# Re-timing of the first routing pass, its expert counts and the token scatters inside the attention loop

A Trainium2 kernel in raw Bass, reviewed for correctness before it was run.

## The reference

~~~python
import numpy as np
import jax
import jax.numpy as jnp
def _softmax(x, axis=-1):
    return jax.nn.softmax(x, axis=axis)
def _gelu(x):
    return jax.nn.gelu(x, approximate=True)
def _silu(x):
    return jax.nn.silu(x)
def _sigmoid(x):
    return jax.nn.sigmoid(x)
def _layernorm(x, axis=-1, eps=1e-05):
    m = jnp.mean(x, axis=axis, keepdims=True)
    v = jnp.var(x, axis=axis, keepdims=True)
    return (x - m) / jnp.sqrt(v + eps)
def _scatter_add(tgt, idx, src, axis=0):
    return tgt.at[idx].add(src)
def _segment_sum(src, seg, n):
    return jax.ops.segment_sum(src, seg, n)
kernel_name = 'mk_seq_preln_d1_jaxref_r8_15c86d'
def setup_inputs(seed: int=0):
    np.random.seed(seed)
    _w = jnp.asarray
    def _L0_attn_setup():
        import jax, jax.numpy as jnp
        import numpy as np
        DIM = 128
        DIM_INNER = 192
        BATCH = 4
        SEQ = 512
        def log_g(x):
            return jnp.where(x >= 0, jnp.log(jax.nn.relu(x) + 0.5), -jax.nn.softplus(-x))
        def associative_scan_log(log_coeffs, log_values):
            a_star = jnp.cumsum(log_coeffs, axis=1)
            log_h0_plus_b = jax.lax.cumlogsumexp(log_values - a_star, axis=1)
            return a_star + log_h0_plus_b
        def _reference_tuple_inner(x, W_hg, b_hg, W_out, b_out, h0):
            seq_len = x.shape[1]
            hg = jnp.einsum('bsd,ed->bse', x, W_hg) + b_hg
            hidden, gate = jnp.split(hg, 2, axis=-1)
            log_coeffs = -jax.nn.softplus(gate)
            log_z = -jax.nn.softplus(-gate)
            log_values = log_z + log_g(hidden)
            prev_log_hidden = jnp.broadcast_to(log_g(h0)[None, None, :], (x.shape[0], 1, h0.shape[0]))
            log_values = jnp.concatenate([prev_log_hidden, log_values], axis=1)
            log_coeffs = jnp.pad(log_coeffs, ((0, 0), (1, 0), (0, 0)))
            log_out = associative_scan_log(log_coeffs, log_values)
            out = jnp.exp(log_out[:, -seq_len:])
            next_hidden = out[:, -1:]
            next_log_hidden = log_out[:, -1:]
            y = jnp.einsum('bsd,ed->bse', out, W_out) + b_out
            return (y, next_hidden, next_log_hidden)
        key = jax.random.key(seed)
        ks = jax.random.split(key, 6)
        s_in = 1.0 / np.sqrt(DIM)
        s_out = 1.0 / np.sqrt(DIM_INNER)
        return {'x': jax.random.normal(ks[0], (BATCH, SEQ, DIM), jnp.float32), 'W_hg': jax.random.normal(ks[1], (2 * DIM_INNER, DIM), jnp.float32) * s_in, 'b_hg': jnp.zeros((2 * DIM_INNER,), jnp.float32), 'W_out': jax.random.normal(ks[2], (DIM, DIM_INNER), jnp.float32) * s_out, 'b_out': jnp.zeros((DIM,), jnp.float32), 'h0': jax.random.normal(ks[3], (DIM_INNER,), jnp.float32)}
    _L0_attn_in = _L0_attn_setup()
    def _L0_ffn_setup():
        import jax, jax.numpy as jnp
        import numpy as np
        B, S, D, H, E, F, K = (2, 128, 128, 16, 8, 512, 2)
        EPS = 1e-05
        def _layernorm(x, g, b):
            mu = jnp.mean(x, axis=-1, keepdims=True)
            var = jnp.mean(jnp.square(x - mu), axis=-1, keepdims=True)
            return (x - mu) * jax.lax.rsqrt(var + EPS) * g + b
        key = jax.random.key(seed)
        ks = jax.random.split(key, 12)
        w = lambda k, shape: jax.random.normal(k, shape, dtype=jnp.float32) * 0.02
        return {'x': jax.random.normal(ks[0], (B, S, D), dtype=jnp.float32), 'ln1_g': jnp.ones((D,), jnp.float32), 'ln1_b': jnp.zeros((D,), jnp.float32), 'ln2_g': jnp.ones((D,), jnp.float32), 'ln2_b': jnp.zeros((D,), jnp.float32), 'Wq': w(ks[1], (D, D)), 'Wk': w(ks[2], (D, D)), 'Wv': w(ks[3], (D, D)), 'Wo': w(ks[4], (D, D)), 'Wg': w(ks[5], (D, E)), 'W1': w(ks[6], (E, D, F)), 'b1': jnp.zeros((E, F), jnp.float32), 'W2': w(ks[7], (E, F, D)), 'b2': jnp.zeros((E, D), jnp.float32)}
    _L0_ffn_in = _L0_ffn_setup()
    _d = {'L0_attn_x': _L0_attn_in['x'], 'L0_attn_W_hg': _L0_attn_in['W_hg'], 'L0_attn_b_hg': _L0_attn_in['b_hg'], 'L0_attn_W_out': _L0_attn_in['W_out'], 'L0_attn_b_out': _L0_attn_in['b_out'], 'L0_attn_h0': _L0_attn_in['h0'], 'L0_ffn_ln1_g': _L0_ffn_in['ln1_g'], 'L0_ffn_ln1_b': _L0_ffn_in['ln1_b'], 'L0_ffn_ln2_g': _L0_ffn_in['ln2_g'], 'L0_ffn_ln2_b': _L0_ffn_in['ln2_b'], 'L0_ffn_Wq': _L0_ffn_in['Wq'], 'L0_ffn_Wk': _L0_ffn_in['Wk'], 'L0_ffn_Wv': _L0_ffn_in['Wv'], 'L0_ffn_Wo': _L0_ffn_in['Wo'], 'L0_ffn_Wg': _L0_ffn_in['Wg'], 'L0_ffn_W1': _L0_ffn_in['W1'], 'L0_ffn_b1': _L0_ffn_in['b1'], 'L0_ffn_W2': _L0_ffn_in['W2'], 'L0_ffn_b2': _L0_ffn_in['b2']}
    _x0 = _d['L0_attn_x']
    _d['L0_attn_x'] = jax.random.normal(jax.random.fold_in(jax.random.key(seed), 1), (32, 256, 128), dtype=_x0.dtype)
    del _x0
    return _d
def reference(L0_attn_x, L0_attn_W_hg, L0_attn_b_hg, L0_attn_W_out, L0_attn_b_out, L0_attn_h0, L0_ffn_ln1_g, L0_ffn_ln1_b, L0_ffn_ln2_g, L0_ffn_ln2_b, L0_ffn_Wq, L0_ffn_Wk, L0_ffn_Wv, L0_ffn_Wo, L0_ffn_Wg, L0_ffn_W1, L0_ffn_b1, L0_ffn_W2, L0_ffn_b2):
    def _L0_attn_ref(x, W_hg, b_hg, W_out, b_out, h0):
        import jax, jax.numpy as jnp
        import numpy as np
        DIM = 128
        DIM_INNER = 192
        BATCH = 4
        SEQ = 512
        def log_g(x):
            return jnp.where(x >= 0, jnp.log(jax.nn.relu(x) + 0.5), -jax.nn.softplus(-x))
        def associative_scan_log(log_coeffs, log_values):
            a_star = jnp.cumsum(log_coeffs, axis=1)
            log_h0_plus_b = jax.lax.cumlogsumexp(log_values - a_star, axis=1)
            return a_star + log_h0_plus_b
        def _reference_tuple_inner(x, W_hg, b_hg, W_out, b_out, h0):
            seq_len = x.shape[1]
            hg = jnp.einsum('bsd,ed->bse', x, W_hg) + b_hg
            hidden, gate = jnp.split(hg, 2, axis=-1)
            log_coeffs = -jax.nn.softplus(gate)
            log_z = -jax.nn.softplus(-gate)
            log_values = log_z + log_g(hidden)
            prev_log_hidden = jnp.broadcast_to(log_g(h0)[None, None, :], (x.shape[0], 1, h0.shape[0]))
            log_values = jnp.concatenate([prev_log_hidden, log_values], axis=1)
            log_coeffs = jnp.pad(log_coeffs, ((0, 0), (1, 0), (0, 0)))
            log_out = associative_scan_log(log_coeffs, log_values)
            out = jnp.exp(log_out[:, -seq_len:])
            next_hidden = out[:, -1:]
            next_log_hidden = log_out[:, -1:]
            y = jnp.einsum('bsd,ed->bse', out, W_out) + b_out
            return (y, next_hidden, next_log_hidden)
        return _reference_tuple_inner(x, W_hg, b_hg, W_out, b_out, h0)[0]
    def _L0_ffn_ref(x, ln1_g, ln1_b, ln2_g, ln2_b, Wq, Wk, Wv, Wo, Wg, W1, b1, W2, b2):
        import jax, jax.numpy as jnp
        import numpy as np
        B, S, D, H, E, F, K = (2, 128, 128, 16, 8, 512, 2)
        EPS = 1e-05
        def _layernorm(x, g, b):
            mu = jnp.mean(x, axis=-1, keepdims=True)
            var = jnp.mean(jnp.square(x - mu), axis=-1, keepdims=True)
            return (x - mu) * jax.lax.rsqrt(var + EPS) * g + b
        Bb, Ss, Dd = x.shape
        Dh = Dd // H
        h = _layernorm(x, ln1_g, ln1_b)
        q = (h @ Wq).reshape(Bb, Ss, H, Dh)
        k = (h @ Wk).reshape(Bb, Ss, H, Dh)
        v = (h @ Wv).reshape(Bb, Ss, H, Dh)
        scores = jnp.einsum('bqhd,bkhd->bhqk', q, k) / jnp.sqrt(jnp.float32(Dh))
        attn = jax.nn.softmax(scores, axis=-1)
        ctx = jnp.einsum('bhqk,bkhd->bqhd', attn, v).reshape(Bb, Ss, Dd)
        x = x + ctx @ Wo
        m = _layernorm(x, ln2_g, ln2_b)
        xt = m.reshape(-1, Dd)
        T = xt.shape[0]
        probs = jax.nn.softmax(xt @ Wg, axis=-1)
        wts, idx = jax.lax.top_k(probs, K)
        wts = wts / jnp.sum(wts, axis=-1, keepdims=True)
        h1 = jax.nn.gelu(jnp.einsum('td,edf->etf', xt, W1) + b1[:, None, :])
        ye = jnp.einsum('etf,efd->etd', h1, W2) + b2[:, None, :]
        sel = ye[idx, jnp.arange(T)[:, None], :]
        moe_out = jnp.sum(wts[..., None] * sel, axis=1).reshape(Bb, Ss, Dd)
        return x + moe_out
    x = L0_attn_x
    x = x + _L0_attn_ref(_layernorm(x, axis=-1), L0_attn_W_hg, L0_attn_b_hg, L0_attn_W_out, L0_attn_b_out, L0_attn_h0)
    x = x + _L0_ffn_ref(_layernorm(x, axis=-1), L0_ffn_ln1_g, L0_ffn_ln1_b, L0_ffn_ln2_g, L0_ffn_ln2_b, L0_ffn_Wq, L0_ffn_Wk, L0_ffn_Wv, L0_ffn_Wo, L0_ffn_Wg, L0_ffn_W1, L0_ffn_b1, L0_ffn_W2, L0_ffn_b2)
    return x
_drawn_inputs = setup_inputs
def setup_inputs(seed=0):
    import zlib
    import numpy as np
    out = dict(_drawn_inputs(seed))
    spreads = {'L0_attn_b_hg': (0.0, 0.1),
     'L0_attn_b_out': (0.0, 0.1),
     'L0_ffn_ln1_g': (1.0, 0.6),
     'L0_ffn_ln1_b': (0.0, 0.8),
     'L0_ffn_ln2_g': (1.0, 0.6),
     'L0_ffn_ln2_b': (0.0, 0.8),
     'L0_ffn_b1': (0.0, 0.8),
     'L0_ffn_b2': (0.0, 0.28)}
    factors = {'L0_attn_h0': 3.165,
     'L0_ffn_Wq': 8.0,
     'L0_ffn_Wk': 8.0,
     'L0_ffn_Wv': 3.4,
     'L0_ffn_Wo': 3.972,
     'L0_ffn_W1': 3.478,
     'L0_ffn_W2': 3.185}
    for name, (base, spread) in spreads.items():
        noise = np.random.default_rng([zlib.crc32(name.encode()), seed]).standard_normal(out[name].shape)
        drawn = base * np.exp(spread * noise) if base else spread * noise
        out[name] = jnp.asarray(drawn.astype(out[name].dtype))
    for name, factor in factors.items():
        out[name] = (out[name] * factor).astype(out[name].dtype)
    return out
~~~

## The kernel before

This version passed the check below.

Parts that the change does not touch are left out, as marked.

~~~python
from contextlib import ExitStack
import numpy as np
import concourse.bass as bass
from concourse import mybir
ALU = mybir.AluOpType
ACT = mybir.ActivationFunctionType
AX = mybir.AxisListType
F32 = mybir.dt.float32
F16 = mybir.dt.float16
I32 = mybir.dt.int32
U32 = mybir.dt.uint32
P = 128
D = 128
NB, SL = 32, 256
T = NB * SL
NT = T // P
NG = NT // 4
NO = NT // 8
DI = 192
HC = DI // 2
HK = 64
NCH = DI // HK
H, DH = 16, 8
NE, F = 8, 512
FC = F // P
BS = 256
SEQ0 = [0, 12, 24, NB]
NP = len(SEQ0) - 1
# ... lines 29 to 33 left out
NBLK = BLK0[-1]
HN = TILE0[1]
TAB0 = [0, 2 * SEQ0[1] * SL // BS - (NE - 1)] + BLK0[2:]
NTAB = max(t1 - t0 for t0, t1 in zip(TAB0, TAB0[1:]))
NCLEAR = -(-NBLK * BS // 512)
EPS = 1e-5
MUL = 32.0
BIG = 3.0e38
C_ID = 0
C_TRI = C_ID + P
C_KEY = C_TRI + P
C_END = C_KEY + NE
def constants():
# ... lines 47 to 52 left out
    edge[:, :, 1, :] = MUL
    return c, edge.reshape(4, -1), blocks
def layer_kernel(nc, x, w_hg, b_hg, w_out, b_out, h0, g1, be1, g2, be2, wq, wk, wv, wo, wg, w1, b1,
                 w2, b2, const, const_sel, const_blk, out):
    x_tok = x.rearrange("b (m p) d -> p (b m) d", p=P)
    out_tok = out.rearrange("b (m p) d -> p (b m) d", p=P)
    xs = nc.dram_tensor("expert_in", (NBLK * BS, 2 * D), F16, kind="Internal").ap()
    ys = nc.dram_tensor("expert_out", (NBLK * BS, D), F32, kind="Internal").ap()
    hl_dram = nc.dram_tensor("qk_parts", (NB, P, 4, SL), F16, kind="Internal").ap()
    ctx = ExitStack()
    with ctx:
        def sb(name, shape, dt=F32):
            return ctx.enter_context(nc.sbuf_tensor(name, shape, dt))
        def sem(name):
            return ctx.enter_context(nc.semaphore(name))
        bank = [ctx.enter_context(nc.psum_tensor(f"bank{k}", [P, 512], F32)) for k in range(8)]
# ... lines 69 to 72 left out
        X = sb("X", [P, NT, D])
        HT = sb("HT", [P, T])
        HTS = HT[:, :].bitcast(F16).rearrange("p (c t) -> p c t", c=2)
        MH = HT[:, :].rearrange("p (n d) -> p n d", d=D)
        V32 = MH
        MHL = HT[:, :].bitcast(F16).rearrange("p (n d) -> p n d", d=2 * D)
        Z = sb("Z", [P, NT, D])
# ... lines 80 to 101 left out
        QK = [sb(f"QK{s}", [P, 4, 2, SL], F16) for s in range(4)]
        VA = [sb(f"VA{s}", [P, 16, 64]) for s in range(2)]
        arena = sb("arena", [P, 8640])
        at = [0]
        def view(n, dt=F32):
# ... lines 107 to 109 left out
            assert at[0] <= 8640
            return v if dt == F32 else v.bitcast(dt)
        at[0] = 6976
        whg = view(2 * 2 * DI, F16).rearrange("p (a c) -> p a c", a=2)
# ... lines 114 to 118 left out
        def gate_view(k, s):
            return zflat[:, (3 * k + s) * 512:(3 * k + s + 1) * 512]
        zg, ag, sh, gv = ([gate_view(k, s) for s in range(3)] for k in range(4))
        whg_in = zflat[:, 6144:6144 + 2 * DI]
# ... lines 123 to 131 left out
        PT = [view(512) for _ in range(8)]
        CT = view(512).rearrange("p (a t) -> p a t", a=2)
# ... lines 134 to 136 left out
        CN = view(2 * D).rearrange("p (t d) -> p t d", t=2)
        CNT = view(SL)
# ... lines 139 to 141 left out
        MT = view(512)
        lgs = [view((t1 - t0) * NE) for t0, t1 in zip(TILE0, TILE0[1:])]
        key, oh1, oh2, l2, cum = (view(HN * NE) for _ in range(5))
        by_token = [view(HN) for _ in range(9)]
# ... lines 146 to 159 left out
        XT = [view(2 * BS, F16).rearrange("p (c t) -> p c t", c=2) for _ in range(4)]
        G32 = [view(FC * BS) for _ in range(2)]
        GH, GL = ([QK[s][:, 2 * k:2 * k + 2, :, :].rearrange("p a b t -> p (a b t)") for s in range(4)]
                  for k in range(2))
        YB = [view(2 * D).rearrange("p (h d) -> p h d", h=2) for _ in range(2)]
# ... lines 165 to 237 left out
        wo_done = sem("wo_done")
        x3_ready = sem("x3_ready")
        wst_in = [sem(f"wst_in{k}") for k in range(2)]
        wsplit = sem("wsplit")
# ... lines 242 to 246 left out
        xh5 = sem("xh5")
        norm_last = sem("norm_last")
        rs_last = sem("rs_last")
        lg_read = sem("lg_read")
        cnt_read = sem("cnt_read")
        xh5a = sem("xh5a")
        xh5d = sem("xh5d")
        tp5 = sem("tp5")
        mt_ready = sem("mt_ready")
        mh_ready = sem("mh_ready")
        base_ready = sem("base_ready")
        lg_done = sem("lg_done")
        tot_ready = sem("tot_ready")
        cnt_sum = sem("cnt_sum")
        dif_ready = sem("dif_ready")
        exp6 = sem("exp6")
        idx_ready = sem("idx_ready")
        tab_ready = sem("tab_ready")
        route_done = sem("route_done")
        scattered = [sem(f"scattered{k}") for k in range(NP)]
        xt_in = [sem(f"xt_in{k}") for k in range(4)]
        x7_ready = sem("x7_ready")
        hi5_ready = sem("hi5_ready")
        b1_done = sem("b1_done")
        b1_added = sem("b1_added")
        w1_own = sem("w1_own")
        id_ready = sem("id_ready")
        up_done = sem("up_done")
        gelu_done = sem("gelu_done")
        gl_ready = sem("gl_ready")
        down_done = sem("down_done")
        yb_ready = sem("yb_ready")
        yb_out = [sem(f"yb_out{k}") for k in range(2)]
        gat_in = [sem(f"gat_in{k}") for k in range(1 + NG - GRP0[1])]
        comb = sem("comb")
        o_out = [sem(f"o_out{k}") for k in range(2)]
        den_ready = sem("den_ready")
        gh_own = sem("gh_own")
        gh_act = sem("gh_act")
        cmb_own = sem("cmb_own")
        NPAR = 24
        ROUTE = [q + 4 for q in SEQ0[1:]]
        ROUTE0 = ROUTE[0]
        LAST = NO - 1
        def stats_at(b):
            return (b - 5) // 4 if b >= 5 and (b - 5) % 4 == 0 and (b - 5) // 4 < LAST else None
        def group_at(b):
            j, g = divmod(b, 4)
            return 2 * j + g if b >= 0 and g < 2 and j < LAST else None
        LEAD = 26
        def flat(ap):
            return ap.rearrange("p a d -> p (a d)")
        def tiles(buf, i):
            return buf[:, 4 * i:4 * i + 4, :]
        def octet(buf, j):
            return buf[:, 8 * j:8 * j + 8, :]
        def used(eng, sem_, n):
            if not isinstance(n, int) or n >= 1:
                eng.wait_ge(sem_, n)
        def part_of(tile):
            return sum(tile >= t for t in TILE0[1:-1])
        def blocks(eng, first, body, next_part=None):
            begin = TAB0[1] // 4 - 1 if next_part else 1
            for b in range(first, 4 * begin):
                if next_part and b == TAB0[1] - 7:
                    next_part(1)
                body(b, b % 4)
            end = NBLK // 4 - 2
            cuts = [(TAB0[2] - 7) // 4] if next_part else []
            for p, (r0, r1) in enumerate(zip([begin] + cuts, cuts + [end])):
                if p:
                    next_part(2)
                with eng.Fori(r0, r1) as r:
                    for q in range(4):
                        body(4 * r + q, q)
            for b in range(4 * end, NBLK):
                body(b, b % 4)
        def exists(b):
            return not isinstance(b, int) or 0 <= b < NBLK
        block = ctx.enter_context(nc.Block())
        @block.sync
        def _(sp):
            def load_x(j):
                sp.dma_start(octet(X, j), x_tok[:, 8 * j:8 * j + 8, :]).then_inc(x_in[j], 16)
            def par(dst, src):
# ... lines 332 to 436 left out
        def _(pool):
# ... lines 438 to 442 left out
            def scaled(dst, src, j, n, t):
                return nc.gpsimd.tensor_scalar(dst, src, rr[j % 2][:, n, t:t + 1], nmr[j % 2][:, n, t:t + 1],
                                               ALU.mult, ALU.add)
            def power1(j):
# ... lines 447 to 570 left out
            def moments5(j):
                T_, S_ = nc.gpsimd.tensor_tensor, nc.gpsimd.tensor_scalar
                pool.wait_ge(st5, j + 1)
                if j:
                    pool.wait_ge(xh5, 2 * j)
                small5(T_, ssum[:, :], mom[:, :, 1], mom[:, :, 4], ALU.add)
                small5(T_, sdif[:, :], mom[:, :, 1], mom[:, :, 4], ALU.subtract)
                small5(T_, sm2[:, :], mom[:, :, 2], mom[:, :, 5], ALU.add)
                pool.wait_ge(ln5_own, 7 * j + 3)
                small5(S_, mean[0][:, :], ssum[:, :], 0.5, 0.0, ALU.mult, ALU.add)
                small5(T_, sq[:, :], sdif[:, :], sdif[:, :], ALU.mult)
                pool.wait_ge(ln5_own, 7 * j + 5)
                small5(S_, sq[:, :], sq[:, :], D / 4.0, 0.0, ALU.mult, ALU.add)
                pool.wait_ge(ln5_own, 7 * j + 6)
                small5(T_, sq[:, :], sm2[:, :], sq[:, :], ALU.add)
                pool.wait_ge(ln5_own, 7 * j + 7)
                S_(vv[0][:, 0, :], sq[:, :], 1.0 / D, EPS, ALU.mult, ALU.add).then_inc(norm5, 1)
                pool.wait_ge(norm5, j + 1)
                T_(rr[0][:, 0, :], vv[0][:, 0, :], mhalf[:, 0, :], ALU.pow).then_inc(rs5, 1)
            def normed5(j, g):
                pool.wait_ge(rs5, j + 1)
                if j >= 2:
                    pool.wait_ge(tp5, 2 * j - 2)
                    pool.wait_ge(mh_ready, j - 1)
                for t in range(4 * g, 4 * g + 4):
                    last = nc.gpsimd.tensor_scalar(xh[j % 2][:, t, :], Z[:, 8 * j + t, :], mean[0][:, t:t + 1],
                                                   rr[0][:, 0, t:t + 1], ALU.subtract, ALU.mult)
                last.then_inc(xh5, 1)
            def hi5(j):
                pool.wait_ge(va_ready, 2 * (4 * j + 4))
                pool.wait_ge(xh5, 2 * j + 2)
                nc.gpsimd.tensor_copy(octet(MHL, j)[:, :, 0:D], xh[j % 2][:, :, :]).then_inc(hi5_ready, 1)
            def lo5(j):
                pool.wait_ge(hi5_ready, j + 1)
                nc.gpsimd.tensor_tensor(octet(MHL, j)[:, :, D:2 * D], xh[j % 2][:, :, :], octet(MHL, j)[:, :, 0:D],
                                        ALU.subtract).then_inc(mh_ready, 1)
            def base(j):
                nc.gpsimd.tensor_tensor(octet(X, j), octet(X, j), octet(Z, j), ALU.add).then_inc(base_ready, 1)
            def scatter(n, k):
                pool.indirect_dma_start(xs, bass.IndirectOffsetOnAxis(idx[:, k, n:n + 1], 0),
                                        MHL[:, n, :], None).then_inc(scattered[part_of(n)], 16)
            def scatter_step(i):
                return 16 * (ROUTE0 + 4) + i * 12 // 5
            sent = [0]
            def scatter_due(before):
                i = sent[0]
                if i < 2 * HN and scatter_step(i) < before:
                    if i == 0:
                        pool.wait_ge(mh_ready, OCT0[1])
                        pool.wait_ge(idx_ready, 1)
                    pool.wait_ge(st_done, min(scatter_step(i), 16 * NB - 1) + 1)
                    scatter(i // 2, i % 2)
                    sent[0] += 1
                    return True
                return False
            for b in range(2, NB + 1):
                if b < NB:
                    expand(b)
                if b - 2 < 2 * NE:
                    split_weight(b - 2)
                j, phase = divmod(b - 6, 4)
                due = 16 * b + 5
                if 0 <= j < LAST and phase == 0:
                    moments5(j)
                    scatter_due(due)
                    normed5(j, 0)
                    scatter_due(due)
                    normed5(j, 1)
                if 0 <= j < LAST and phase == 1:
                    hi5(j)
                    scatter_due(due)
                    lo5(j)
                if 0 <= j < LAST and phase == 2:
                    base(j)
                while scatter_due(due):
                    pass
            while scatter_due(32 * NB):
                pass
            for n in range(HN, NT):
                if n == HN + 8:
                    pool.wait_ge(norm_last, 1)
                    nc.gpsimd.tensor_tensor(rr[1][:, 0, :], vv[1][:, 0, :], mhalf[:, 0, :], ALU.pow)\
                        .then_inc(rs_last, 1)
                if n == HN + 12:
                    lo5(LAST)
# ... lines 656 to 661 left out
            pool.wait_ge(base_ready, NO)
            for p in range(NP):
                pool.wait_ge(scattered[p], 32 * (TILE0[p + 1] - TILE0[p]))
            for part in range(NP):
                for s in range(2):
                    pool.wait_ge(yb_out[s], 16 * ((BLK0[part + 1] + 1 - s) // 2))
# ... lines 668 to 674 left out
        def _(act):
            def copy(dst, src):
                return nc.scalar.activation(dst, src, ACT.Copy)
            def normed1(j):
                act.wait_ge(nmr1, j + 1)
# ... lines 680 to 705 left out
            def gates(u):
                s, c, k = u % 3, u % NCH, u % 2
                H_, G_ = bank[2 * k][:, :], bank[2 * k + 1][:, :]
# ... lines 709 to 747 left out
                if i >= 1:
                    parts3(i - 1)
            def exp_step(t):
                act.wait_ge(st_done, t + 1)
                if t >= 8:
                    act.wait_ge(pv_done, t // 4 - 1)
                nc.scalar.activation(PT[t % 8], bank[3 + t % 2][:, :], ACT.Exp, scale=DH ** -0.5)\
                    .then_inc(exp_done, 1)
            def max_evac(n):
                act.wait_ge(nmt_done, n + 1)
                if n >= 2:
                    act.wait_ge(nmt_in[(n - 2) % 4], 16 * ((n - 2) // 4 + 1))
                nc.scalar.activation(nmt[n % 2], bank[7][0:H, 0:SL], ACT.Copy, scale=1.0 / MUL)\
                    .then_inc(nmt_ready, 1)
            def ctx_evac(b):
                act.wait_ge(pv_done, 4 * b + 4)
                if b:
                    act.wait_ge(ctt_done, b)
                copy(CT, bank[5][:, :].rearrange("p (a t) -> p a t", a=2)).then_inc(ct_ready, 1)
            def cnt_evac(b):
                act.wait_ge(cnt_done, b + 1)
                nc.scalar.activation(CNT, bank[6][:, 0:SL], ACT.Identity, bias=bqkv[:, 2:3]).then_inc(cnt_ready, 1)
            def mt_evac(k):
                act.wait_ge(tp5, k + 1)
                if k:
                    act.wait_ge(lg_done, k)
                nc.scalar.activation(MT, bank[6][:, :], ACT.Identity, bias=aff[:, 3:4], scale=aff[:, 2:3])\
                    .then_inc(mt_ready, 1)
            def exp_gate(part):
                act.wait_ge(dif_ready, part + 1)
                n = TILE0[part + 1] - TILE0[part]
                nc.scalar.activation(w_2[:, 0:n], dif[:, 0:n], ACT.Exp).then_inc(exp6, 1)
            for s in range(2):
                act.wait_ge(hl_out[s], 16 * NG // 2)
            max_evac(0)
            for b in range(NB + 1):
                for c in range(16):
                    if b < NB:
                        exp_step(16 * b + c)
                    if c == 0 and group_at(b - 7) is not None:
                        mt_evac(group_at(b - 7))
                    for part in range(NP - 1):
                        if c == 2 and b == ROUTE[part] + 2:
                            exp_gate(part)
                    if b > 0 and c == 3:
                        ctx_evac(b - 1)
                    if b + 1 < NB and c == 9:
                        max_evac(b + 1)
                    if b > 0 and c == 10:
                        cnt_evac(b - 1)
            act.wait_ge(nmr5, 1)
            act.wait_ge(tp5, 2 * LAST - 2)
            act.wait_ge(mh_ready, LAST - 1)
            for t in range(4):
                last = nc.scalar.activation(xh[LAST % 2][:, t, :], Z[:, 8 * LAST + t, :], ACT.Identity,
                                            bias=nmr[1][:, 0, t:t + 1], scale=rr[1][:, 0, t:t + 1])
            last.then_inc(xh5a, 1)
            for g in range(2):
                act.wait_ge(tp5, 2 * LAST + g + 1)
                nc.scalar.activation(MT_last[g], bank[g][:, :], ACT.Identity, bias=aff[:, 3:4], scale=aff[:, 2:3])\
                    .then_inc(mt_ready, 1)
            act.wait_ge(xh5a, 1)
            act.wait_ge(xh5d, 1)
            copy(octet(MHL, LAST)[:, :, 0:D], xh[LAST % 2][:, :, :]).then_inc(hi5_ready, 1)
            exp_gate(NP - 1)
            act.wait_ge(tab_ready, 1)
            def gelu(b, q):
                s = q % 2
                e = act.value_load(blke[0:1, bass.ds(b, 1)], min_val=0, max_val=NE - 1)
                act.wait_ge(up_done, b + 1)
                used(act, gl_ready, b - 1)
                for c in range(FC):
                    last = nc.scalar.activation(G32[s][:, BS * c:BS * c + BS],
                                                bank[2 + 2 * s + c // 2][:, BS * (c % 2):BS * (c % 2) + BS],
                                                ACT.Gelu_apprx_tanh, bias=b1s[:, bass.ds(e * FC + c, 1)])
                last.then_inc(gelu_done, 1)
                used(act, down_done, b - 3)
                act.wait_ge(gelu_done, b + 1)
                copy(GH[q][:, 0:2 * BS], G32[s][:, 0:2 * BS]).then_inc(gh_act, 1)
            def experts(b, q):
                if exists(b + 2):
                    gelu(b + 2, (q + 2) % 4)
            blocks(act, -2, experts, next_part=lambda p: act.wait_ge(tab_ready, p + 1))
        @block.vector
        def _(dve):
            V = nc.vector
# ... lines 834 to 988 left out
            def ctx_add(b):
                dve.wait_ge(wo_done, b + 1)
                z2 = Z[:, 2 * b:2 * b + 2, :]
                V.tensor_tensor(z2, bank[7][:, 0:2 * D].rearrange("p (n d) -> p n d", d=D), z2, ALU.add)\
                    .then_inc(x3_ready, 1)
            def stat5(j, t):
                if t == 0:
                    dve.wait_ge(x3_ready, 4 * j + 4)
                    if j:
                        dve.wait_ge(norm5, j)
# ... lines 999 to 1010 left out
            def by_tile(v):
                return v.rearrange("p (n e) -> p n e", e=NE)
            def by_expert(v):
                return v.rearrange("p (e n) -> p e n", e=NE)
            def route(part):
                nt, nb = TILE0[part + 1] - TILE0[part], TAB0[part + 1] - TAB0[part]
# ... lines 1017 to 1021 left out
                of_blocks = slice(TAB0[part], TAB0[part + 1])
                sums = bank[4][:, 0:2 * NE] if part == NP - 1 else bank[7][:, 320:320 + 2 * NE]
                def over_e(v):
                    return v[:, :, None].broadcast_to([P, nt, NE])
                keys = cst[:, None, C_KEY:C_KEY + NE].broadcast_to([P, nt, NE])
                if part < NP - 1:
                    dve.wait_ge(lg_read, GRP0[part + 1])
                dve.wait_ge(ones_ready, 1)
# ... lines 1030 to 1054 left out
                dve.wait_ge(cnt_sum, part + 1)
                V.tensor_copy(cnts, sums).then_inc(cnt_read, 1)
                dve.wait_ge(cnt_read, part + 1)
                yield
                number, before = cnts[:, 0:NE], cnts[:, NE:2 * NE]
# ... lines 1060 to 1081 left out
                yield
                start = (0.0, endb[:, 2 * NE - 1:2 * NE], float(BLK0[NP - 1]))[part]
                step(V.tensor_tensor_scan(ends, ones[:, 0:ns], nblk[:, 0:ns], start, ALU.mult, ALU.add))
                yield
# ... lines 1086 to 1095 left out
                yield
                if part < NP - 1:
                    if part == 0:
                        step(V.tensor_scalar(rows, ends, float(BS), None, ALU.mult))
# ... lines 1100 to 1126 left out
                yield
                ends = (endb[0:1, 0:NE], endb[0:1, :], endl[0:1, :])[part]
                ne = 3 * NE if part == 1 else NE
                past = blkc[:, 0:nb * ne].rearrange("p (b e) -> p b e", e=ne)
                step(V.tensor_tensor(past, blkn[:, of_blocks, None].broadcast_to([1, nb, ne]),
                                     ends[:, None, :].broadcast_to([1, nb, ne]), ALU.is_ge))
                yield
                step(V.tensor_reduce(blkf[:, 0:nb], past, AX.X, ALU.add))
                yield
                if part == 1:
                    step(V.tensor_copy(blki[:, 0:nb], blkf[:, 0:nb]))
                    yield
                    V.tensor_scalar(blke[:, of_blocks], blki[:, 0:nb], NE - 1, None, ALU.bitwise_and)\
                        .then_inc(tab_ready, 1)
                else:
                    V.tensor_scalar(blke[:, of_blocks], blkf[:, 0:nb], float(NE - 1), None, ALU.min)\
                        .then_inc(tab_ready, 1)
                yield
                dve.wait_ge(exp6, part + 1)
                step(V.tensor_scalar(w_1, w_2, 1.0, None, ALU.add))
                yield
                step(V.reciprocal(wts[:, 0, of_tiles], w_1))
                yield
                V.tensor_tensor(wts[:, 1, of_tiles], w_2, wts[:, 0, of_tiles], ALU.mult).then_inc(route_done, 1)
                for done in (idx_ready, tab_ready, route_done):
                    dve.wait_ge(done, part + 1)
                yield
            routes = [route(part) for part in range(NP - 1)]
            for u in range(LEAD):
                max_chunk(u)
            for b in range(NB + 1):
                for c in range(16):
                    if 16 * b + c + LEAD < 16 * NB:
                        max_chunk(16 * b + c + LEAD)
                    if stats_at(b) is not None and c < 8:
                        stat5(stats_at(b), c)
                    if c == 5 and 2 <= b < 2 + NE:
                        if group_at(b - 7) is not None:
                            dve.wait_ge(lg_done, group_at(b - 7) + 1)
                        b1_add(b - 2)
                    if c == 6 and group_at(b - 7) is not None:
                        read_logits(group_at(b - 7))
                    for r0, rest in zip(ROUTE, routes):
                        if 16 * r0 + 6 <= 16 * b + c < 16 * r0 + 22 or 16 * r0 + 37 <= 16 * b + c < 16 * r0 + 78:
                            next(rest, None)
                            if 16 * b + c + LEAD >= 16 * NB:
                                next(rest, None)
                    if b > 0 and c == 6:
                        ctx_norm(b - 1)
                    if b > 0 and c == 13:
                        ctx_add(b - 1)
            for rest in routes:
                for _ in rest:
                    pass
            s = LAST % 2
            dve.wait_ge(x3_ready, NB)
            dve.wait_ge(norm5, LAST)
            stats(LAST, Z)
            moments(LAST, norm_last)
            dve.wait_ge(rs_last, 1)
            V.scalar_tensor_tensor(nmr[s][:, 0, :], mean[s][:, :], -1.0, rr[s][:, 0, :], ALU.mult, ALU.mult)\
                .then_inc(nmr5, 1)
            dve.wait_ge(tp5, 2 * LAST - 2)
            dve.wait_ge(mh_ready, LAST - 1)
            for t in range(4, 8):
                last = V.tensor_scalar(xh[s][:, t, :], Z[:, 8 * LAST + t, :], mean[s][:, t:t + 1],
                                       rr[s][:, 0, t:t + 1], ALU.subtract, ALU.mult)
            last.then_inc(xh5d, 1)
            dve.wait_ge(lg_done, 2 * NO)
            step(V.tensor_copy(lgs[NP - 1][:, -8 * NE:], bank[2][:, 0:8 * NE]))
            dve.wait_ge(lg_read, 2 * LAST)
            for _ in route(NP - 1):
                pass
            def split(b, q):
                dve.wait_ge(gelu_done, b + 1)
                used(dve, down_done, b - 3)
                V.tensor_copy(GH[q][:, 2 * BS:], G32[q % 2][:, 2 * BS:]).then_inc(gh_own, 1)
                dve.wait_ge(gh_act, b + 1)
                dve.wait_ge(gh_own, b + 1)
                V.tensor_tensor(GL[q], G32[q % 2], GH[q], ALU.subtract).then_inc(gl_ready, 1)
            def y_out(b, s):
                e = dve.value_load(blke[0:1, bass.ds(b, 1)], min_val=0, max_val=NE - 1)
                dve.wait_ge(down_done, b + 1)
                used(dve, yb_out[s], 8 * (b - s))
                parts = bank[6 + s][:, :].rearrange("p (h k d) -> p h k d", h=2, k=2)
# ... lines 1212 to 1243 left out
        def _(pe):
            def mm(dst, lhsT, rhs, start=True, stop=True):
                return nc.tensor.matmul(dst, lhsT, rhs, start=start, stop=stop)
            def transposes(bk, src, t0):
                for t in range(4):
                    last = nc.tensor.transpose(bk[:, P * t:P * t + P], src[:, t0 + t, :], ident)
                return last
            pe.wait_ge(const_in, 16)
            for j in range(NO):
# ... lines 1253 to 1335 left out
            def st_half(t, kt):
                n, g, j = t // 16, t // 4 % 4, t % 4
                k = QK[n % 4][32 * j:32 * j + 32, g, :, :]
                return mm(bank[3 + t % 2][:, SL * kt:SL * kt + SL], k[:, 1, P * kt:P * kt + P], k[:, 0, :])
            def s_half(u, qt):
                n, g, j = u // 16, u // 4 % 4, u % 4
                k = QK[n % 4][32 * j:32 * j + 31, g, :, :]
                return mm(bank[u % 3][:, SL * qt:SL * qt + SL], k[:, 0, P * qt:P * qt + P], k[:, 1, :])
            def st_waits(t):
                if t % 16 == 0:
# ... lines 1346 to 1385 left out
            def max_t(n):
                pe.wait_ge(max_done, 16 * n + 16)
                if n > 0:
                    pe.wait_ge(nmt_ready, n)
                    pe.wait_ge(x3_ready, max(n - 2, 0))
                for qt in range(2):
                    last = mm(bank[7][0:H, P * qt:P * qt + P], nmax[n % 2][:, qt, :], ident)
                last.then_inc(nmt_done, 1)
            def b1_shift(k, half):
                if half == 0:
                    pe.wait_ge(wst_in[k % 2], 16 * (k // 2 + 1))
                    pe.wait_ge(x3_ready, k + 1)
                for c in range(FC // 2 * half, FC // 2 * half + FC // 2):
                    last = mm(bank[7][:, 256 + FC * k + c:256 + FC * k + c + 1], wst[k % 2][:, P * c:P * c + P],
# ... lines 1400 to 1412 left out
                pe.wait_ge(cn_ready, b + 1)
                for qt in range(2):
                    last = nc.tensor.transpose(bank[6][:, P * qt:P * qt + P], CN[:, qt, :], ident)
                last.then_inc(cnt_done, 1)
            def ctx_o(b, more):
                pe.wait_ge(cnt_ready, b + 1)
                if more:
                    pe.wait_ge(nmt_ready, b + 3)
                for qt in range(2):
                    last = mm(bank[7][:, P * qt:P * qt + P], CNT[:, P * qt:P * qt + P], wos[:, :])
                last.then_inc(wo_done, 1)
            def tp5_group(k):
                j, g = divmod(k, 2)
                pe.wait_ge(xh5, k + 1)
                transposes(bank[6], xh[j % 2], 4 * g).then_inc(tp5, 1)
            def logits(k, dst, mt, tiles=range(4)):
                if tiles[0] == 0:
                    pe.wait_ge(mt_ready, k + 1)
                for t in tiles:
                    last = mm(dst[:, NE * t:NE * t + NE], mt[:, P * t:P * t + P], wgs[:, :])
                if tiles[-1] == 3:
                    last.then_inc(lg_done, 1)
            def counts(part, dst):
                pe.wait_ge(tot_ready, part + 1)
                mm(dst[:, 0:NE], ones[:, 0:P], tot)
                mm(dst[:, NE:2 * NE], cst[:, C_TRI:C_TRI + P], tot).then_inc(cnt_sum, 1)
            pe.wait_ge(lo_ready, NG - 1)
            pe.wait_ge(v3_ready, NG - 1)
            for u in range(LEAD):
                scores(0, u, False, True)
                if u == 17:
                    max_t(0)
            pe.wait_ge(lo_ready, NG)
            pe.wait_ge(v3_ready, NG)
            for t in range(16 * NB + 16):
                b, c = t // 16, t % 16
                if b < NB:
                    scores(t, t + LEAD, True, t + LEAD < 16 * NB)
                if c % 4 == 2 and 6 <= t < 16 * NB + 6:
                    pv((t - 6) // 4)
                if c < 2 and 2 <= b < 2 + NE:
                    b1_shift(b - 2, c)
                if c in (3, 4) and group_at(b - 7) is not None:
                    pe.wait_ge(x3_ready, b - 1)
                    pe.wait_ge(lg_read, group_at(b - 7))
                    logits(group_at(b - 7), bank[7][:, 288:288 + 4 * NE], MT, range(2 * c - 6, 2 * c - 4))
                for part in range(NP - 1):
                    if c == 3 and b == ROUTE[part] + 2:
                        pe.wait_ge(x3_ready, b - 1)
                        counts(part, bank[7][:, 320:320 + 2 * NE])
                if b > 0 and c == 5:
                    if group_at(b - 7) is not None:
                        pe.wait_ge(mt_ready, group_at(b - 7) + 1)
                    ctx_t(b - 1)
                if b + 1 < NB and c == 8:
                    if 2 <= b < 2 + NE:
                        pe.wait_ge(b1_added, b - 1)
                    if group_at(b - 7) is not None:
                        pe.wait_ge(lg_read, group_at(b - 7) + 1)
                    if b - 2 in ROUTE:
                        pe.wait_ge(cnt_read, ROUTE.index(b - 2) + 1)
                    max_t(b + 1)
                if b > 0 and c == 9:
                    ctx_n(b - 1)
                if b > 0 and c == 12:
                    ctx_o(b - 1, b + 1 < NB)
                if c == 13 and group_at(b - 6) is not None:
                    tp5_group(group_at(b - 6))
            pe.wait_ge(x3_ready, NB)
            pe.wait_ge(xh5a, 1)
            transposes(bank[0], xh[LAST % 2], 0).then_inc(tp5, 1)
            pe.wait_ge(xh5d, 1)
            transposes(bank[1], xh[LAST % 2], 4).then_inc(tp5, 1)
            for g in range(2):
                logits(2 * LAST + g, bank[2][:, 4 * NE * g:4 * NE * g + 4 * NE], MT_last[g])
            counts(NP - 1, bank[4][:, 0:2 * NE])
            pe.wait_ge(tab_ready, 1)
            pe.wait_ge(cnt_read, NP)
            pe.wait_ge(wsplit, 4 * NE)
            def expert_of(b):
                return pe.value_load(blke[0:1, bass.ds(b, 1)], min_val=0, max_val=NE - 1)
            def up_part(w, e, c):
                return w[:, bass.ds(e, 1), P * c:P * c + P].rearrange("p a f -> p (a f)")
            def up(b, q, e):
                for c in range(FC):
                    dst = bank[2 + 2 * (q % 2) + c // 2][:, BS * (c % 2):BS * (c % 2) + BS]
                    mm(dst, up_part(w1h, e, c), XT[q][:, 0, :], stop=False)
                    yield
                    mm(dst, up_part(w1h, e, c), XT[q][:, 1, :], start=False, stop=False)
                    yield
                    last = mm(dst, up_part(w1l, e, c), XT[q][:, 0, :], start=False)
                    if c < FC - 1:
                        yield
                last.then_inc(up_done, 1)
                yield
            def down(b, q, e):
                for h in range(2):
                    dst = bank[6 + q % 2][:, 2 * P * h:2 * P * h + 2 * P]
                    for c in range(FC):
                        x = slice(BS * c + P * h, BS * c + P * h + P)
                        w = w2p[:, bass.ds(e, 1), c, :, :].rearrange("p a k d -> p (a k d)")
                        mm(dst, GH[q][:, x], w, start=c == 0, stop=False)
                        yield
                        w = w2p[:, bass.ds(e, 1), c, 0, :].rearrange("p a d -> p (a d)")
                        last = mm(dst[:, 0:P], GL[q][:, x], w, start=False, stop=c == FC - 1)
                        if h == 0 or c < FC - 1:
                            yield
                last.then_inc(down_done, 1)
                yield
            known = {}
            def experts(b):
# ... lines 1524 to 1536 left out
                for turn in range(12):
                    for _ in zip(range(1), ups):
                        pass
                    for _ in zip(range(1 + turn % 2), downs):
                        pass
                    if turn == 4 and exists(b + 4):
                        if b + 4 in TAB0:
                            pe.wait_ge(tab_ready, TAB0.index(b + 4) + 1)
                        known[b + 4] = expert_of(b + 4)
            for b in range(-3, NBLK):
                experts(b)
def kernel(**inputs):
# ... lines 1549 to 1578 left out
    args = [nc.dram_tensor(k, v.shape, mybir.dt.from_np(v.dtype), kind="ExternalInput").ap()
            for k, v in arrays.items()]
    args.append(nc.dram_tensor("out", (NB, SL, D), F32, kind="ExternalOutput").ap())
    layer_kernel(nc, *args)
    return run_bass_kernel_spmd(nc, [arrays], core_ids=[0]).results[0]["out"]
~~~

## The change

The first part's expert routing is spread over more sequences of the attention loop, so that its vector steps no longer bunch up beside the softmax work. Sixteen steps before the count matmul go four to a sequence over sequences 16 to 19, the count moves to sequence 20 through `COUNT`, and the remaining steps follow at four and then six per sequence. The first part's scatters start later, at `SEND0`, and run two loop steps apart. The counts are issued ahead of the logits, because sequence 20 also carries a logits group in the same PSUM bank.

~~~diff
--- before.py
+++ after.py
@@ -285,9 +285,10 @@
         gh_act = sem("gh_act")
         cmb_own = sem("cmb_own")
         NPAR = 24
         ROUTE = [q + 4 for q in SEQ0[1:]]
-        ROUTE0 = ROUTE[0]
+        COUNT = [ROUTE[0] + 4, ROUTE[1] + 2]
+        SEND0 = ROUTE[0] + 9
         LAST = NO - 1
         def stats_at(b):
             return (b - 5) // 4 if b >= 5 and (b - 5) % 4 == 0 and (b - 5) // 4 < LAST else None
         def group_at(b):
@@ -609,9 +610,9 @@
             def scatter(n, k):
                 pool.indirect_dma_start(xs, bass.IndirectOffsetOnAxis(idx[:, k, n:n + 1], 0),
                                         MHL[:, n, :], None).then_inc(scattered[part_of(n)], 16)
             def scatter_step(i):
-                return 16 * (ROUTE0 + 4) + i * 12 // 5
+                return 16 * SEND0 + 2 * i
             sent = [0]
             def scatter_due(before):
                 i = sent[0]
                 if i < 2 * HN and scatter_step(i) < before:
@@ -786,9 +787,9 @@
                         exp_step(16 * b + c)
                     if c == 0 and group_at(b - 7) is not None:
                         mt_evac(group_at(b - 7))
                     for part in range(NP - 1):
-                        if c == 2 and b == ROUTE[part] + 2:
+                        if c == 2 and b == COUNT[part]:
                             exp_gate(part)
                     if b > 0 and c == 3:
                         ctx_evac(b - 1)
                     if b + 1 < NB and c == 9:
@@ -1165,9 +1166,13 @@
                             dve.wait_ge(lg_done, group_at(b - 7) + 1)
                         b1_add(b - 2)
                     if c == 6 and group_at(b - 7) is not None:
                         read_logits(group_at(b - 7))
-                    for r0, rest in zip(ROUTE, routes):
+                    if ROUTE[0] <= b < COUNT[0] and c in (1, 3, 10, 12):
+                        next(routes[0])
+                    if b == COUNT[0] and c in (6, 9, 11, 15) or b > COUNT[0] and c in (1, 3, 7, 9, 11, 15):
+                        next(routes[0], None)
+                    for r0, rest in zip(ROUTE[1:], routes[1:]):
                         if 16 * r0 + 6 <= 16 * b + c < 16 * r0 + 22 or 16 * r0 + 37 <= 16 * b + c < 16 * r0 + 78:
                             next(rest, None)
                             if 16 * b + c + LEAD >= 16 * NB:
                                 next(rest, None)
@@ -1451,16 +1456,16 @@
                 if c % 4 == 2 and 6 <= t < 16 * NB + 6:
                     pv((t - 6) // 4)
                 if c < 2 and 2 <= b < 2 + NE:
                     b1_shift(b - 2, c)
+                for part in range(NP - 1):
+                    if c == 3 and b == COUNT[part]:
+                        pe.wait_ge(x3_ready, b - 1)
+                        counts(part, bank[7][:, 320:320 + 2 * NE])
                 if c in (3, 4) and group_at(b - 7) is not None:
                     pe.wait_ge(x3_ready, b - 1)
                     pe.wait_ge(lg_read, group_at(b - 7))
                     logits(group_at(b - 7), bank[7][:, 288:288 + 4 * NE], MT, range(2 * c - 6, 2 * c - 4))
-                for part in range(NP - 1):
-                    if c == 3 and b == ROUTE[part] + 2:
-                        pe.wait_ge(x3_ready, b - 1)
-                        counts(part, bank[7][:, 320:320 + 2 * NE])
                 if b > 0 and c == 5:
                     if group_at(b - 7) is not None:
                         pe.wait_ge(mt_ready, group_at(b - 7) + 1)
                     ctx_t(b - 1)
@@ -1468,10 +1473,10 @@
                     if 2 <= b < 2 + NE:
                         pe.wait_ge(b1_added, b - 1)
                     if group_at(b - 7) is not None:
                         pe.wait_ge(lg_read, group_at(b - 7) + 1)
-                    if b - 2 in ROUTE:
-                        pe.wait_ge(cnt_read, ROUTE.index(b - 2) + 1)
+                    if b in COUNT:
+                        pe.wait_ge(cnt_read, COUNT.index(b) + 1)
                     max_t(b + 1)
                 if b > 0 and c == 9:
                     ctx_n(b - 1)
                 if b > 0 and c == 12:
~~~

## The check

The check is the build for the chip, then a run in the instruction-level simulator with its race detector on. The run must end, and the outputs must be finite and agree with the reference within bounds. The ways it can end:

A. it passes
B. a data race: two accesses to the same memory (SBUF, PSUM or DRAM) that nothing orders, a PSUM bank conflict among them
C. a semaphore race: a wait that different increments can meet, or an increment or clear that is not ordered with a wait and can change what the wait sees
D. deadlock or hang: instructions wait on each other for ever, whether the build finds the cycle, the simulator stops, or the run times out
E. NaN or inf turns up in an output or on the way
F. wrong values: finite, but they differ from the reference by more than the check allows
G. a read of memory that was never written or still holds another tile's data, or an access out of bounds
H. the build refuses the kernel: no space, an operand or instruction that the hardware rules do not allow, or a check of the builder such as low-precision accumulation
I. the chip stops the program with an error

## The review, before the run

Constants: `SEQ0 = [0, 12, 24, 32]`, so `ROUTE = [16, 28, 36]`, `COUNT = [20, 30]` and `SEND0 = 25`. Part 0 covers 12 sequences, which is 24 tiles or 6 groups. The table's own lines are not shown, but `GRP0[1]` has to be 6.

**Start of the route generator (least trusted).** Before its first shown `yield`, `route(0)` executes `dve.wait_ge(lg_read, GRP0[part + 1])`, that is `lg_read >= 6`. The increments come from `read_logits`, one per group. This agrees with PE waiting for `lg_read` at `group_at(b - 7) + 1` and with the tail wait `2 * LAST`.

DVE calls `read_logits(group_at(b - 7))` at `c == 6`. Group 5 satisfies `2*j + g = 5`, so j = 2, g = 1 and b - 7 = 9. It is therefore read at b = 16, c = 6. After sequence 15 the semaphore stands at 5.

The old window opened at `16 * r0 + 6`, which is (16, 6), directly after that read in program order. The new condition `ROUTE[0] <= b < COUNT[0] and c in (1, 3, 10, 12)` first fires at (16, 1). There DVE waits for 6, and the only instruction that can supply the sixth increment is DVE's own, five steps later in the same in-order stream.

PE cannot help. Its logits for group 5 are at (16, 3) and (16, 4), and they only raise `lg_done`. With DVE stopped, `max_done` stops. PE then blocks on reuse of the three score banks, and ACT and Pool block behind it. The only escape would be a `yield` among the five hidden lines at the head of `route`, which look like slice set-up. Even one such yield would not do, because (16, 3) also precedes the read.

**Step counts otherwise.** Four sequences of four steps give 16, as in the old first window. The 17th `next`, at (20, 6), takes the `cnt_sum` wait if the hidden part has exactly 16 yields. PE waits for `cnt_read` at (20, 8), and the next DVE slot is (20, 9). One extra yield would therefore hang here too, where the old layout had slack. From (20, 6) to (28, 3) there are 4 + 42 + 2 = 48 steps against 41 before. Part 0 thus ends before part 1 reuses `key`, `oh1`, `cum`, `dif` and `w_2` at (28, 6).

**Bank 7 at sequence 20.** `group_at(13)` is 7, so counts (columns 320:336) and logits (288:320) now share the slot. Counts wait `x3_ready >= 19`, so the previous `ctx_add` read is over. They are issued before the logits, and DVE reads the logits before the counts, presumably behind `lg_done`. `max_t` waits on both `lg_read` and `cnt_read`. Each matmul is a single start/stop, so cleared written-bits lose nothing. This is safe.

**Sequence 30.** `group_at(23)` is None, and part 1's count timing equals the old `ROUTE[1] + 2`. Safe.

**exp_gate.** At (20, 2) it waits `dif_ready`, which is produced in the first 16 steps. `exp6` is waited on late. Safe.

**Scatters.** Steps run from 400 to 494, inside 512, with the cap on the `st_done` wait unchanged. By (24, 15) 28 post-count steps are done, about the same as before the old start, so `idx_ready` should be up. There are still 48 scatters, so the `scattered` totals hold.

**Tables and shapes.** `tab_ready` for part 0 is consumed on ACT and PE only after attention. No shape, dtype, address or arithmetic changed, so numerics and bounds are not a concern.

Chances: A 4%, B 2%, C 1%, D 90%, E 0.5%, F 1%, G 0.5%, H 1%, I 0%.
Forecast: D.

## The result

The version deadlocked.

~~~text
DeadlockException: Deadlock detected!
simulate(): machine quiescent with 15 timeline(s) still parked — deadlock:
  core 0 I-1270: parked on SemWait { wait: SyncWait { sync_type: semaphore, id: 177, ant_name: Some("pv_done"), wait_mode: sem_ge_imm, wait_value: Some(68), wait_reg: None }, receive_overhead_ns: 35 }
  core 0 I-1271: parked on DeviceAcquire { device: Engine { engine: Pool, component: WAIT_STAGE }, role: OTHER, parts: DeviceParts { mask: 65535, mode: 0 } }
  core 0 I-1273: parked on DeviceAcquire { device: Engine { engine: Pool, component: WAIT_STAGE }, role: OTHER, parts: DeviceParts { mask: 65535, mode: 0 } }
  core 0 I-12853: parked on DeviceAcquire { device: Engine { engine: PE, component: WAIT_STAGE }, role: OTHER, parts: DeviceParts { mask: 65535, mode: 0 } }
  core 0 I-12853: parked on SemWait { wait: SyncWait { sync_type: semaphore, id: 168, ant_name: Some("max_done"), wait_mode: sem_ge_imm, wait_value: Some(285), wait_reg: None }, receive_overhead_ns: 29 }
  core 0 I-12854: parked on DeviceAcquire { device: Engine { engine: PE, component: WAIT_STAGE }, role: OTHER, parts: DeviceParts { mask: 65535, mode: 0 } }
  core 0 I-12855: parked on DeviceAcquire { device: Engine { engine: PE, component: WAIT_STAGE }, role: OTHER, parts: DeviceParts { mask: 65535, mode: 0 } }
  core 0 I-12856: parked on DeviceAcquire { device: Engine { engine: PE, component: WAIT_STAGE }, role: OTHER, parts: DeviceParts { mask: 65535, mode: 0 } }
  core 0 I-12859: parked on DeviceAcquire { device: Engine { engine: PE, component: WAIT_STAGE }, role: OTHER, parts: DeviceParts { mask: 65535, mode: 0 } }
  core 0 I-356: parked on SemWait { wait: SyncWait { sync_type: semaphore, id: 170, ant_name: Some("nmt_ready"), wait_mode: sem_ge_imm, wait_value: Some(18), wait_reg: None }, receive_overhead_ns: 0 }
  core 0 I-3641: parked on SemWait { wait: SyncWait { sync_type: semaphore, id: 175, ant_name: Some("st_done"), wait_mode: sem_ge_imm, wait_value: Some(262), wait_reg: None }, receive_overhead_ns: 4 }
  core 0 I-7363: parked on SemWait { wait: SyncWait { sync_type: semaphore, id: 196, ant_name: Some("lg_read"), wait_mode: sem_ge_imm, wait_value: Some(6), wait_reg: None }, receive_overhead_ns: 11 }
  Core 0: DVE waits for an instruction of its own.
  The program has branches, so an instruction said to be still to come may never run.
[cut]
~~~

## The repair

A later version passed the same check. Against the failing version:

~~~diff
--- before.py
+++ after.py
@@ -1161,19 +1161,19 @@
                         max_chunk(16 * b + c + LEAD)
                     if stats_at(b) is not None and c < 8:
                         stat5(stats_at(b), c)
                     if c == 5 and 2 <= b < 2 + NE:
                         if group_at(b - 7) is not None:
                             dve.wait_ge(lg_done, group_at(b - 7) + 1)
                         b1_add(b - 2)
                     if c == 6 and group_at(b - 7) is not None:
                         read_logits(group_at(b - 7))
-                    if ROUTE[0] <= b < COUNT[0] and c in (1, 3, 10, 12):
+                    if 16 * ROUTE[0] + 7 <= 16 * b + c < 16 * COUNT[0] + 4 and c in (1, 3, 10, 12):
                         next(routes[0])
                     if b == COUNT[0] and c in (6, 9, 11, 15) or b > COUNT[0] and c in (1, 3, 7, 9, 11, 15):
                         next(routes[0], None)
                     for r0, rest in zip(ROUTE[1:], routes[1:]):
                         if 16 * r0 + 6 <= 16 * b + c < 16 * r0 + 22 or 16 * r0 + 37 <= 16 * b + c < 16 * r0 + 78:
                             next(rest, None)
                             if 16 * b + c + LEAD >= 16 * NB:
                                 next(rest, None)
                     if b > 0 and c == 6:
~~~

## Why

**The lines.** The fault is the new start of the first routing pass on DVE:

`if ROUTE[0] <= b < COUNT[0] and c in (1, 3, 10, 12):`
`next(routes[0])`

`ROUTE[0]` is 16, so the first `next` falls at (b, c) = (16, 1). The head of `route(0)` contains `dve.wait_ge(lg_read, GRP0[part + 1])`. The tool prints that wait with the value 6.

**Code order on DVE.** The waiter comes first, at (16, 1). The holder comes later in the same stream, at (16, 6): `if c == 6 and group_at(b - 7) is not None: read_logits(group_at(b - 7))`. At b = 16, `group_at(9)` gives j = 2, g = 1, which is group 5, the sixth group. That read makes the sixth `lg_read` increment. DVE issues in order, so it never gets past the wait to reach the read. The tool says so: "DVE waits for an instruction of its own." The old window opened at `16 * r0 + 6`, and the read stands just above it in the same trip, so the order held there.

**The other parked engines agree in number.**
- `max_chunk` runs `LEAD` = 26 ahead. At (16, 1) it issues chunk 257 + 26 = 283, which makes 284 chunks. The 285th belongs to (16, 2), behind the wait.
- PE is parked on `max_done` 285. With three score banks, that is the reuse of a bank by score 287, which belongs to step 261, or (16, 5).
- The wait on `st_done` 262 fits `act.wait_ge(st_done, t + 1)` with t = 261, the same step.
- By (16, 5) PE has passed its logits for group 5 at c = 3 and 4, which need `lg_read` at 5. So the semaphore stands at exactly 5. The logits have been issued, and only DVE's read is missing.
- The waits on `pv_done` 68 and `nmt_ready` 18 need PE work beyond step 261, so they are consequences.

**The repair.** The condition becomes `16 * ROUTE[0] + 7 <= 16 * b + c < 16 * COUNT[0] + 4`, that is 263 to 323, with the same four values of c. The first `next` is now at (16, 10), after `read_logits` at (16, 6). The upper bound matters as well. Skipping (16, 1) and (16, 3) loses two calls, and (20, 1) and (20, 3) give them back. The total stays 2 + 12 + 2 = 16 before the step at (20, 6), which PE's wait for `cnt_read` at (20, 8) depends on.

This is a cure: the wait is unchanged, and its producer now precedes it.

**Lines with no part in it.** `SEND0`, the new scatter spacing, `COUNT` in `exp_gate` and on PE, and the counts issued ahead of the logits all remain in the version that passed.

**Not settled.** The bodies of `read_logits`, `scores` and `max_chunk` are left out. One increment per call is inferred from the waits that use them. The dump does not print an engine for every parked wait.

## On a chip

Yes, a chip would hang: the VectorE queue is strict FIFO (the Trainium skill, "PSUM — Partial Sum Buffer"), so an instruction held on `lg_read` blocks the later one that would raise it. The skill's "Debugging Trainium Hangs" lists an unsatisfiable set of semaphore waits as a cause of kernel hangs; no chip run is shown.

## The review in hindsight

The review was right, in letter and in cause. The deciding step was to turn the group read and the new first `next` into (b, c) pairs on one engine: the read of group 5 at (16, 6), the wait for six at (16, 1). It then asked which instruction could supply the sixth increment, found only DVE's own, and ruled PE out because its logits raise `lg_done` alone.

In this step it marked two things as unseen: the value of `GRP0[1]`, and whether a `yield` precedes the wait. The tool's wait value of 6 settles the first. The second is settled by the count: `max_done` had not reached 285, so DVE stopped before (16, 2), and the only route call up to there is the first one.

Its secondary worry, that an extra `yield` before the `cnt_sum` wait would also hang, did not come about. The repaired version keeps 16 calls before (20, 6) and passes.

## What to carry to other kernels

When a hand-interleaved step is moved to an earlier slot, list every semaphore it waits on and find the slot where the same engine makes the last increment it needs. If that slot comes later in the engine's own in-order stream and no other instruction can supply the increment, the program hangs whatever the other engines do. When the start of such a schedule is then shifted, recount the slots up to the next fixed meeting point, as the repair did by moving both ends of its window.
